# A change to a kernel

A Trainium2 kernel in raw Bass. Each change is traced through the code before it is run; then its result is given, and at the end why.

## The reference

~~~python
import numpy as np
import jax
import jax.numpy as jnp
def _softmax(x, axis=-1):
    return jax.nn.softmax(x, axis=axis)
def _gelu(x):
    return jax.nn.gelu(x, approximate=True)
def _silu(x):
    return jax.nn.silu(x)
def _sigmoid(x):
    return jax.nn.sigmoid(x)
def _layernorm(x, axis=-1, eps=1e-05):
    m = jnp.mean(x, axis=axis, keepdims=True)
    v = jnp.var(x, axis=axis, keepdims=True)
    return (x - m) / jnp.sqrt(v + eps)
def _scatter_add(tgt, idx, src, axis=0):
    return tgt.at[idx].add(src)
def _segment_sum(src, seg, n):
    return jax.ops.segment_sum(src, seg, n)
kernel_name = 'mk_xattn_seq_d1_seqx_r2_e184a8'
def setup_inputs(seed: int=0):
    np.random.seed(seed)
    _w = jnp.asarray
    def _rec_inputs():
        import jax
        import jax.numpy as jnp
        _rk = jax.random.key(seed)
        x = -0.0001108 + 0.9999 * jax.random.normal(jax.random.fold_in(_rk, 1), (2, 2048, 640), jnp.float32)
        _lenS = 2048 - jax.random.randint(jax.random.fold_in(_rk, 7), (2,), 0, max(1, 2048 // 4) + 1, jnp.int32)
        _lenS2 = 154 - jax.random.randint(jax.random.fold_in(_rk, 8), (2,), 0, max(1, 154 // 4) + 1, jnp.int32)
        _ctx_2048P = jax.random.normal(jax.random.fold_in(_rk, 11), (2, 16, 1024), jnp.float32)
        _ctx_2048c = jax.random.dirichlet(jax.random.fold_in(_rk, 511), 0.3 * jnp.ones((16,), jnp.float32), (2, 154))
        _ctx_2048t = jnp.einsum('bsk,bkd->bsd', _ctx_2048c, _ctx_2048P)
        _ctx_2048t = _ctx_2048t * jax.lax.rsqrt(jnp.mean(jnp.square(_ctx_2048t)) + 1e-12) * 0.953939
        ctx_2048 = -0.000395056 + 1.00006 * (_ctx_2048t + 0.3 * jax.random.normal(jax.random.fold_in(_rk, 611), (2, 154, 1024), jnp.float32))
        return (x, ctx_2048)
    x, ctx_2048 = _rec_inputs()
    def _L0_xattn_setup():
        import jax, jax.numpy as jnp
        import numpy as np
        NUM_HEADS = 20
        TEXT_LEN = 77
        IP_SCALE = 1.0
        def _attend(q, k, v, sm_scale):
            scores = jnp.einsum('bhsd,bhld->bhsl', q, k) * sm_scale
            probs = jax.nn.softmax(scores, axis=-1)
            return jnp.einsum('bhsl,bhld->bhsd', probs, v)
        def _split_heads(x, h):
            b, s, c = x.shape
            return x.reshape(b, s, h, c // h).transpose(0, 2, 1, 3)
        def _merge_heads(x):
            b, h, s, d = x.shape
            return x.transpose(0, 2, 1, 3).reshape(b, s, h * d)
        key = jax.random.key(seed)
        ks = jax.random.split(key, 8)
        B, S, C, CC, L = (8, 2048, 640, 1024, TEXT_LEN + 4)
        sd_q = 1.0 / np.sqrt(C)
        sd_kv = 1.0 / np.sqrt(CC)
        return {'hidden_states': jax.random.normal(ks[0], (B, S, C), jnp.float32), 'encoder_hidden_states': jax.random.normal(ks[1], (B, L, CC), jnp.float32), 'Wq': jax.random.normal(ks[2], (C, C), jnp.float32) * sd_q, 'Wk': jax.random.normal(ks[3], (C, CC), jnp.float32) * sd_kv, 'Wv': jax.random.normal(ks[4], (C, CC), jnp.float32) * sd_kv, 'Wk_ip': jax.random.normal(ks[5], (C, CC), jnp.float32) * sd_kv, 'Wv_ip': jax.random.normal(ks[6], (C, CC), jnp.float32) * sd_kv, 'Wo': jax.random.normal(ks[7], (C, C), jnp.float32) * sd_q, 'bo': jnp.zeros((C,), jnp.float32)}
    _L0_xattn_all = _L0_xattn_setup()
    _L0_xattn_in = {k: v for k, v in _L0_xattn_all.items() if k in ('Wq', 'Wk', 'Wv', 'Wk_ip', 'Wv_ip', 'Wo', 'bo')}
    del _L0_xattn_all
    return {'x': x, 'ctx_2048': ctx_2048, 'L0_xattn_Wq': _L0_xattn_in['Wq'], 'L0_xattn_Wk': _L0_xattn_in['Wk'], 'L0_xattn_Wv': _L0_xattn_in['Wv'], 'L0_xattn_Wk_ip': _L0_xattn_in['Wk_ip'], 'L0_xattn_Wv_ip': _L0_xattn_in['Wv_ip'], 'L0_xattn_Wo': _L0_xattn_in['Wo'], 'L0_xattn_bo': _L0_xattn_in['bo']}
def reference(x, ctx_2048, L0_xattn_Wq, L0_xattn_Wk, L0_xattn_Wv, L0_xattn_Wk_ip, L0_xattn_Wv_ip, L0_xattn_Wo, L0_xattn_bo):
    import jax
    import jax.numpy as jnp
    def _L0_xattn_ref(hidden_states, encoder_hidden_states, Wq, Wk, Wv, Wk_ip, Wv_ip, Wo, bo):
        import jax, jax.numpy as jnp
        import numpy as np
        NUM_HEADS = 20
        TEXT_LEN = 77
        IP_SCALE = 1.0
        def _attend(q, k, v, sm_scale):
            scores = jnp.einsum('bhsd,bhld->bhsl', q, k) * sm_scale
            probs = jax.nn.softmax(scores, axis=-1)
            return jnp.einsum('bhsl,bhld->bhsd', probs, v)
        def _split_heads(x, h):
            b, s, c = x.shape
            return x.reshape(b, s, h, c // h).transpose(0, 2, 1, 3)
        def _merge_heads(x):
            b, h, s, d = x.shape
            return x.transpose(0, 2, 1, 3).reshape(b, s, h * d)
        residual = hidden_states
        B, S, C = hidden_states.shape
        H = NUM_HEADS
        D = C // H
        sm_scale = 1.0 / jnp.sqrt(jnp.asarray(D, hidden_states.dtype))
        text = encoder_hidden_states[:, :TEXT_LEN, :]
        ip = encoder_hidden_states[:, TEXT_LEN:, :]
        q = _split_heads(hidden_states @ Wq.T, H)
        k = _split_heads(text @ Wk.T, H)
        v = _split_heads(text @ Wv.T, H)
        out_text = _merge_heads(_attend(q, k, v, sm_scale))
        k_ip = _split_heads(ip @ Wk_ip.T, H)
        v_ip = _split_heads(ip @ Wv_ip.T, H)
        out_ip = _merge_heads(_attend(q, k_ip, v_ip, sm_scale))
        out = out_text + IP_SCALE * out_ip
        out = out @ Wo.T + bo
        return out + residual
    x = _L0_xattn_ref(x, ctx_2048, L0_xattn_Wq, L0_xattn_Wk, L0_xattn_Wv, L0_xattn_Wk_ip, L0_xattn_Wv_ip, L0_xattn_Wo, L0_xattn_bo)
    return x
_drawn_inputs = setup_inputs
def setup_inputs(seed=0):
    import zlib
    import numpy as np
    out = dict(_drawn_inputs(seed))
    spreads = {'L0_xattn_bo': (0.0, 0.1)}
    factors = {}
    for name, (base, spread) in spreads.items():
        noise = np.random.default_rng([zlib.crc32(name.encode()), seed]).standard_normal(out[name].shape)
        drawn = base * np.exp(spread * noise) if base else spread * noise
        out[name] = jnp.asarray(drawn.astype(out[name].dtype))
    for name, factor in factors.items():
        out[name] = (out[name] * factor).astype(out[name].dtype)
    return out
~~~

## The kernel

This version passes the check below. Parts that the changes do not touch are left out, as marked.

~~~python
from contextlib import ExitStack
import numpy as np
import concourse.bass as bass
from concourse import mybir
ACT = mybir.ActivationFunctionType
ALU = mybir.AluOpType
AXIS = mybir.AxisListType
F32 = mybir.dt.float32
F32R = mybir.dt.float32r
P = 128
BATCHES, SEQ, C, CTX_C = 2, 2048, 640, 1024
HEADS, KEYS, BRANCHES = 20, 77, 2
D = C // HEADS
SCALE = float(np.float32(1.0) / np.sqrt(np.float32(D)))
GROUP = P // D
GROUPS = C // P
CTX_CHUNKS = CTX_C // P
N = 256
SUB = N // P
TILES = BATCHES * SEQ // N
STEPS = TILES // BATCHES
UNITS = TILES * GROUPS
BLK = GROUP * KEYS
SHIFT_ROW = 3 * D
STACK = SHIFT_ROW + BRANCHES
MAXES = SUB * BRANCHES
# ... lines 27 to 33 stand in the diff
        carry, c = divmod(c, GROUPS * BATCHES)
        self.t, self.c = t + carry, c
        self.batch, self.g = divmod(c, GROUPS)
        self.slot = c % 2
        self.fixed = isinstance(self.t, int)
    def plus(self, k):
        return Unit(self.t, self.c + k)
    def tile_plus(self, k):
        return Unit(self.t, self.c - self.g + k * GROUPS)
    def number(self, scale=1, plus=0):
        return self.t * (GROUPS * BATCHES * scale) + (self.c * scale + plus)
    def tile(self, scale=1, plus=0):
        return self.t * (BATCHES * scale) + (self.batch * scale + plus)
    def uses_of_slot(self, scale=1):
        return self.t * (GROUPS * BATCHES // 2 * scale) + (self.c // 2 + 1) * scale
    def exists(self):
        return not self.fixed or 0 <= self.t < STEPS
# ... lines 51 to 53 left out
def build(nc, x_d, ctx_d, wq_d, wk_d, wv_d, wo_d, bo_d, out_d):
    with ExitStack() as stack:
        def sbuf(name, shape, dt=F32, scope=stack):
            return scope.enter_context(nc.sbuf_tensor(name, shape, dt))
        def psum(name):
            return stack.enter_context(nc.psum_tensor(name, [P, 512], F32))
# ... lines 60 to 67 stand in the diff
        v = sbuf("v", [P, BRANCHES, BATCHES, C])
        bo = sbuf("bo", [P, GROUPS])
        ident = sbuf("ident", [P, P])
        sum_first = sbuf("sum_first", [P, D])
        sum_one = sbuf("sum_one", [P, 2 * D])
        low_rows = sbuf("low_rows", [P, 1])
        spread = sbuf("spread", [P, BRANCHES * GROUPS, GROUP, D], F32R)
        x_raw = sbuf("x_raw", [P, GROUPS, N])
        x_hi = sbuf("x_hi", [P, BATCHES, GROUPS, N], F32R)
        x_lo = sbuf("x_lo", [P, BATCHES, GROUPS, N], F32R)
        q_hi = sbuf("q_hi", [P, 2, N], F32R)
# ... lines 79 to 90 stand in the diff
        attn_lo = sbuf("attn_lo", [P, GROUPS, N], F32R)
        inv = sbuf("inv", [P, N])
        inv_hi = sbuf("inv_hi", [P, N], F32R)
        inv_parts = sbuf("inv_parts", [P, N], F32R)
        q_ps = psum("q_ps")
        x_ps = psum("x_ps")
        a_ps = [psum("a_ps0"), psum("a_ps1")]
        b_ps = [psum("b_ps0"), psum("b_ps1")]
# ... lines 99 to 110 stand in the diff
        consts = sem("consts")
        low_rows_done = sem("low_rows_done")
        shift_done = sem("shift_done")
# ... lines 114 to 122 stand in the diff
        q_acc = sem("q_acc")
        q_hi_done = sem("q_hi_done")
        q_top_done = sem("q_top_done")
        q_low_done = sem("q_low_done")
        q_third = [sem(f"q_third{s}") for s in range(2)]
        a_ready, a_drained = sem("a_ready"), sem("a_drained")
# ... lines 129 to 131 left out
        pv_drained = sem("pv_drained")
        inv_done = sem("inv_done")
        x_ready, x_drained = sem("x_ready"), sem("x_drained")
        attn_done = sem("attn_done")
        attn_hi_done, attn_lo_done = sem("attn_hi_done"), sem("attn_lo_done")
        res_loaded = sem("res_loaded")
# ... lines 138 to 144 stand in the diff
            def pair(t):
                for c in range(GROUPS * BATCHES):
                    emit(Unit(t, c))
            pair(0)
            with emit.engine.Fori(1, STEPS - 1) as t:
                pair(t)
            pair(STEPS - 1)
            for c in range(TAIL):
# ... lines 153 to 173 stand in the diff
                    sp.dma_start(q_stack[SHIFT_ROW + br:SHIFT_ROW + br + 1, u.slot].bitcast(F32),
                                 max_rows[br * GROUP:(br + 1) * GROUP, u.slot, :].bitcast(F32)).then_inc(max_in[u.slot], DMA)
            def store(u, m):
                wait(sp, x_drained, u.tile(X_ITEMS, GROUPS + m + 1))
                sp.dma_start(out_d[u.t, u.batch, :, m, :], res[:, m, :]).then_inc(stored, DMA)
            def third_block(u):
                wait(sp, q_top_done, u.number(1, 1))
                sp.dma_start(q_stack[2 * D:3 * D, u.slot].bitcast(F32),
                             q_stack[0:D, u.slot].bitcast(F32)).then_inc(q_third[u.slot], DMA)
            def emit(u):
# ... lines 184 to 186 left out
                    if tile.exists():
                        store(tile, m)
                if u.exists() and u.plus(1).exists():
                    maxima(u.plus(1))
                if u.exists() and u.plus(2).exists():
                    third_block(u.plus(2))
# ... lines 193 to 199 stand in the diff
                    sp.dma_start(x_raw[:], x_d[ahead.t, ahead.batch]).then_inc(x_loaded, DMA)
            third_block(Unit(0, 0))
            maxima(Unit(0, 0))
            third_block(Unit(0, 1))
            emit.engine = sp
            stages(emit)
            sp.wait_ge(stored, TILES * GROUPS * DMA)
        @block.gpsimd
        def _(pool):
            nc.gpsimd.memset(ident[:], 0.0).then_inc(consts, 1)
            pool.wait_ge(consts, 1)
            nc.gpsimd.affine_select(out=ident[:], in_=ident[:], compare_op=ALU.not_equal, fill=1.0, base=0,
                                    pattern=[[-1, P]], channel_multiplier=1).then_inc(consts, 1)
            nc.gpsimd.memset(sum_one[:], 0.0).then_inc(consts, 1)
            nc.gpsimd.memset(sum_first[:], 1.0).then_inc(consts, 1)
            pool.wait_ge(consts, 4)
            nc.gpsimd.memset(sum_one[:, D - 1:2 * D:HALF], 1.0).then_inc(consts, 1)
            for c in (0, HALF):
                nc.gpsimd.memset(sum_first[:, c + 1:c + BRANCHES * GROUPS], 0.0).then_inc(consts, 1)
            nc.gpsimd.memset(k_diag[:, 1].bitcast(F32), 0.0).then_inc(zeroed, 1)
            nc.gpsimd.memset(spread[:].bitcast(F32), 0.0).then_inc(consts, 1)
            for step, row in enumerate((0, HALF)):
                pool.wait_ge(consts, 8 + step)
                nc.gpsimd.affine_select(out=spread[:], in_=spread[:], compare_op=ALU.not_equal, fill=1.0, base=-row,
                                        pattern=[[-1, BRANCHES * GROUPS], [-D, GROUP], [0, D]],
                                        channel_multiplier=1).then_inc(consts, 1)
            def split_x(u):
                wait(pool, x_hi_done, u.tile(1, 1))
                nc.gpsimd.tensor_tensor(x_lo[:, u.batch], x_raw[:], x_hi[:, u.batch].bitcast(F32),
                                        ALU.subtract).then_inc(x_lo_done, 1)
# ... lines 230 to 235 left out
            def attn_low(u):
                wait(pool, attn_hi_done, u.number(1, 1))
                nc.gpsimd.tensor_tensor(attn_lo[:, u.g, :], attn[:, u.g, :], attn_hi[:, u.g, :].bitcast(F32),
                                        ALU.subtract).then_inc(attn_lo_done, 1)
            def emit(u):
                before, ahead = u.tile_plus(-1), u.tile_plus(1)
                if u.g == 0 and u.exists() and ahead.exists() and not (u.fixed and u.number() == 0):
                    split_x(ahead)
# ... lines 244 to 246 left out
                                        (add_branches, 4), (attn_low, 3), (attn_low, 4)]}.get(u.g, []):
                        step(before.plus(g))
            split_x(Unit(0, 0))
            split_x(Unit(0, GROUPS))
            emit.engine = pool
# ... lines 252 to 262 stand in the diff
                wait(act, q_low_done, u.number(1, -1))
                nc.scalar.activation(q_hi[:, u.slot, :], q_ps[:, 0:N], ACT.Copy).then_inc(q_hi_done, 1)
            def q_top(u, heads):
                wait(act, b_ready, u.number(GROUP, -GROUP))
                wait(act, q_hi_done, u.number(1, 1))
                for j in heads:
                    done = nc.scalar.activation(q_stack[0:D, u.slot, j, :],
                                                q_hi[j * D:(j + 1) * D, u.slot, :].bitcast(F32), ACT.Copy)
                    if j == GROUP - 1:
                        done.then_inc(q_top_done, 1)
            def exp(u, j):
                wait(act, b_ready, u.number(GROUP, j + 1))
                if j == 0:
                    wait(act, pv_ready, u.number())
                nc.scalar.activation(probs[0:KEYS, j, :], b_ps[j % 2][0:KEYS, :], ACT.Exp).then_inc(b_drained, 1)
            def keep_pv(u):
                wait(act, pv_ready, u.number(1, 1))
                wait(act, x_drained, u.tile(X_ITEMS, u.g + 1 - X_ITEMS))
                nc.scalar.activation(pv_sb[:, u.g, :], pv_ps[:], ACT.Copy).then_inc(pv_drained, 1)
            def split_x(u):
                wait(act, x_loaded, u.tile(DMA, DMA))
                wait(act, q_acc, u.number(1, -GROUPS))
                nc.scalar.activation(x_hi[:, u.batch], x_raw[:], ACT.Copy).then_inc(x_hi_done, 1)
            def attn_high(u):
                wait(act, attn_done, u.number(1, 1))
                nc.scalar.activation(attn_hi[:, u.g, :], attn[:, u.g, :], ACT.Copy).then_inc(attn_hi_done, 1)
            def emit(u):
# ... lines 290 to 305 left out
                    attn_parts(3, 4)
                if u.exists() and nxt.exists():
                    q_high(nxt)
                    q_top(nxt, range(GROUP))
                if u.g == 1:
# ... lines 311 to 348 stand in the diff
        def _(dve):
# ... lines 350 to 358 stand in the diff
            dve.wait_ge(shift_done, 1)
            for br in range(BRANCHES):
# ... lines 361 to 366 stand in the diff
                for j in range(GROUP):
                    rows = slice(j * D, (j + 1) * D)
                    done = nc.vector.tensor_tensor(q_stack[D:2 * D, u.slot, j, :], q_ps[rows, 0:N],
                                                   q_hi[rows, u.slot, :].bitcast(F32), ALU.subtract)
                done.then_inc(q_low_done, 1)
            def max_piece(u, k):
                item = u.number(A_ITEMS, k)
                sub, br = divmod(k, BRANCHES)
                wait(dve, a_ready, u.number(A_ITEMS, k + 1))
                bank = a_ps[(u.c * A_ITEMS + k) % 2]
                nc.vector.tensor_reduce(row_max[:, u.slot, sub, br * GROUP:(br + 1) * GROUP],
                                        bank[:, 0:BLK].rearrange("p (j n) -> p j n", j=GROUP), AXIS.X,
                                        ALU.max).then_inc(a_drained, 1)
            def max_turned(u):
                wait(dve, a_ready, u.number(A_ITEMS, A_ITEMS))
                wait(dve, max_in[u.slot], u.uses_of_slot(BRANCHES * DMA) - BRANCHES * DMA)
                nc.vector.tensor_copy(max_rows[:, u.slot, :],
                                      a_ps[(u.c * A_ITEMS + MAXES) % 2][0:BRANCHES * GROUP, 0:N]).then_inc(a_drained, 1)
            def invert_sums(u):
                wait(dve, pv_ready, u.number(1, GROUPS))
                wait(dve, x_ready, u.tile(X_ITEMS, GROUPS - X_ITEMS))
                nc.vector.reciprocal(inv[:], sum_ps[:, 0:N]).then_inc(inv_done, 1)
# ... lines 389 to 393 left out
            def normalise(u):
                wait(dve, x_ready, u.tile(X_ITEMS, u.g + 1))
                wait(dve, pv_drained, u.number(1, 1))
                wait(dve, attn_done, u.number(1, -1))
                nc.vector.tensor_tensor(scaled[:, u.slot, :], x_ps[:], pv_sb[:, u.g, :],
                                        ALU.mult).then_inc(x_drained, 1)
            def finish(u, m):
                wait(dve, x_ready, u.tile(X_ITEMS, GROUPS + m + 1))
                if m == 0:
                    wait(dve, res_loaded, u.tile(DMA, DMA))
                nc.vector.scalar_tensor_tensor(out=res[:, m, :], in0=x_ps[:, 0:N], scalar=bo[:, m:m + 1],
                                               in1=res[:, m, :], op0=ALU.add, op1=ALU.add).then_inc(x_drained, 1)
            def emit(u):
# ... lines 407 to 410 left out
                def end(what, k):
# ... lines 412 to 417 left out
                if u.g == 2:
                    end(normalise, 4)
                turn(2)
                turn(3)
                turn(MAXES)
# ... lines 423 to 426 left out
                if u.g == 1:
                    end(normalise, 2)
                if u.exists() and u.plus(2).exists():
                    q_low(u.plus(2))
                if u.g == 0:
                    end(normalise, 0)
                if u.g == 1:
# ... lines 434 to 468 stand in the diff
            stages(emit)
        @block.tensor
        def _(pe):
            def three_pass(out, hi, lo, moving_hi, moving_lo):
                steps = [(w, m, k) for w, m in ((hi, moving_hi), (lo, moving_hi), (hi, moving_lo)) for k in range(GROUPS)]
                for n, (w, m, k) in enumerate(steps):
                    yield lambda w=w, m=m, k=k, n=n: nc.tensor.matmul(
                        out, w(k), m(k), start=(n == 0), stop=(n == len(steps) - 1), skip_group_check=True)
            def project_q(u):
                cols = slice(u.g * P, (u.g + 1) * P)
                steps = list(three_pass(q_ps[:, 0:N], lambda k: wq_hi[:, k, cols], lambda k: wq_lo[:, k, cols],
                                        lambda k: x_hi[:, u.batch, k, :], lambda k: x_lo[:, u.batch, k, :]))
                def first():
                    if u.g == 0:
                        wait(pe, x_lo_done, u.tile(1, 1))
                    wait(pe, q_low_done, u.number())
                    steps[0]()
                return [first, *steps[1:-1], lambda: steps[-1]().then_inc(q_acc, 1)]
            def max_scores(u, k):
                sub, br = divmod(k, BRANCHES)
                if k == 0:
                    wait(pe, q_hi_done, u.number(1, 1))
                wait(pe, a_drained, u.number(A_ITEMS, k - 1))
                nc.tensor.matmul(a_ps[(u.c * A_ITEMS + k) % 2][:, 0:BLK], q_hi[:, u.slot, sub * P:(sub + 1) * P],
                                 k_diag[:, br, u.g, u.batch].rearrange("p j n -> p (j n)"),
                                 start=True, stop=True).then_inc(a_ready, 1)
            def turn_maxima(u):
                wait(pe, a_drained, u.number(A_ITEMS, MAXES))
                for sub in range(SUB):
                    done = nc.tensor.transpose(
                        a_ps[(u.c * A_ITEMS + MAXES) % 2][0:BRANCHES * GROUP, sub * P:(sub + 1) * P],
                        row_max[:, u.slot, sub, :], ident[:])
                done.then_inc(a_ready, 1)
            def scores(u, j):
                if j == 0:
                    wait(pe, q_low_done, u.number(1, 1))
                    wait(pe, q_third[u.slot], u.uses_of_slot(DMA))
                    wait(pe, max_in[u.slot], u.uses_of_slot(BRANCHES * DMA))
                wait(pe, b_drained, u.number(GROUP, j - 1))
                for br in range(BRANCHES):
                    done = nc.tensor.matmul(b_ps[j % 2][0:KEYS, br * N:(br + 1) * N],
                                            k_stack[0:STACK, br, u.g * GROUP + j, u.batch, :],
                                            q_stack[0:STACK, u.slot, j, :], start=True, stop=True)
                done.then_inc(b_ready, 1)
            def sums_and_pv(u):
                wait(pe, b_drained, u.number(GROUP, GROUP))
                if u.g == 0:
                    wait(pe, inv_done, u.tile(INV_STEPS, 1 - INV_STEPS))
                wait(pe, pv_drained, u.number())
                for br in range(BRANCHES):
                    c = BRANCHES * u.g + br
                    first = c == 0
# ... lines 521 to 525 left out
                for br in range(BRANCHES):
                    for j in range(GROUP):
                        h = u.g * GROUP + j
                        done = nc.tensor.matmul(pv_ps[j * D:(j + 1) * D, br * N:(br + 1) * N],
                                                v[:, br, u.batch, h * D:(h + 1) * D],
                                                probs[:, j, br * N:(br + 1) * N], start=True, stop=True)
                done.then_inc(pv_ready, 1)
            def spread_inverse(u):
# ... lines 534 to 536 left out
                for br in range(BRANCHES):
                    sel = spread[:, BRANCHES * u.g + br].rearrange("p j d -> p (j d)")
                    done = nc.tensor.matmul(x_ps[:, br * N:(br + 1) * N], sel, inv_parts[:], start=True, stop=True)
                done.then_inc(x_ready, 1)
            def project_out(u, m):
                cols = slice(m * P, (m + 1) * P)
                steps = list(three_pass(x_ps[:, 0:N], lambda k: wo_hi[:, k, cols], lambda k: wo_lo[:, k, cols],
# ... lines 544 to 549 stand in the diff
                def first_low():
                    if m == 0:
                        wait(pe, attn_lo_done, u.number(1, GROUPS))
                    steps[2 * GROUPS]()
                return [first, *steps[1:2 * GROUPS], first_low, *steps[2 * GROUPS + 1:-1],
                        lambda: steps[-1]().then_inc(x_ready, 1)]
            def emit(u):
# ... lines 557 to 587 left out
                find_max(MAXES)
# ... lines 589 to 591 left out
                run(out)
                if u.exists():
                    sums_and_pv(u)
                if u.g == 0:
                    spread_to(0)
                if u.g == 1:
# ... lines 598 to 646 stand in the diff
def kernel(x, ctx_2048, L0_xattn_Wq, L0_xattn_Wk, L0_xattn_Wv, L0_xattn_Wk_ip, L0_xattn_Wv_ip, L0_xattn_Wo, L0_xattn_bo):
    import concourse.bacc as bacc
# ... lines 649 to 655 stand in the diff
        "x_in": np.ascontiguousarray(x.reshape(BATCHES, STEPS, N, GROUPS, P).transpose(1, 0, 4, 3, 2)),
        "ctx_in": np.ascontiguousarray(ctx.reshape(BATCHES, BRANCHES, KEYS, CTX_CHUNKS, P).transpose(4, 3, 1, 0, 2)),
        "wq_in": chunked(L0_xattn_Wq),
        "wk_in": np.stack([chunked(L0_xattn_Wk), chunked(L0_xattn_Wk_ip)]),
        "wv_in": np.stack([chunked(L0_xattn_Wv), chunked(L0_xattn_Wv_ip)]),
        "wo_in": chunked(L0_xattn_Wo),
        "bo_in": np.ascontiguousarray(np.asarray(L0_xattn_bo).reshape(GROUPS, P).T),
    }
    nc = bacc.Bacc("TRN2", target_bir_lowering=False, num_devices=1)
    args = [nc.dram_tensor(name, a.shape, mybir.dt.from_np(a.dtype), kind="ExternalInput").ap()
            for name, a in arrays.items()]
    out = nc.dram_tensor("y_out", (STEPS, BATCHES, P, GROUPS, N), F32, kind="ExternalOutput").ap()
    build(nc, *args, out)
    y = run_bass_kernel_spmd(nc, [arrays], core_ids=[0]).results[0]["y_out"]
    return np.ascontiguousarray(y.transpose(1, 0, 4, 3, 2)).reshape(BATCHES, SEQ, C)
~~~

## The check

Each version is built for the chip and then run in the instruction-level simulator with its race detector on. The run must end, and the outputs must be finite and agree with the reference within bounds. A version can fail by a data race, a semaphore race, a deadlock, NaN or inf, wrong values, a read of memory that it has not written, or a refusal by the build. The simulator fills memory that was never written with NaN and refuses most reads of bytes that still belong to an earlier tile. The race detector takes semaphore waits and drains, with what follows from them, as order. Queue order serves between TensorE's matmuls and transposes, except in the row-tile case below; on another engine it does not order a compute instruction's write after an earlier compute instruction's read, whatever the distance. It also counts as data races, when nothing orders them, two engines on one PSUM bank and 32-partition quadrant, reads included; two matmuls from different row tiles of one tiling mode into one bank and quadrant; and two Pool instructions in which different Q7 cores both read or both write the same 16 partitions, the cores being counted from each operand's start partition. A wait on an engine's compute instruction covers its earlier compute instructions. Most reads of SBUF or PSUM bytes last written under another tensor's name are refused, padding included.

## Change 1, to the kernel above

~~~diff
--- before.py
+++ after.py
@@ -27,7 +27,7 @@
 A_ITEMS = MAXES + 1
 X_ITEMS = 2 * GROUPS
 HALF = D // 2
-V_COLS = C // 2
+PIECES = [(0, 1), (1, 2), (2, 4), (4, 6), (6, 8)]
 DMA = 16
 class Unit:
     def __init__(self, t, c):
@@ -60,8 +60,11 @@
         def sem(name):
             return stack.enter_context(nc.semaphore(name))
         wq_hi = sbuf("wq_hi", [P, GROUPS, C], F32R)
+        wo_hi = sbuf("wo_hi", [P, GROUPS, C], F32R)
+        with ExitStack() as raw:
+            wq_raw = sbuf("wq_raw", [P, GROUPS, C], scope=raw)
+            wo_raw = sbuf("wo_raw", [P, GROUPS, C], scope=raw)
         wq_lo = sbuf("wq_lo", [P, GROUPS, C], F32R)
-        wo_hi = sbuf("wo_hi", [P, GROUPS, C], F32R)
         wo_lo = sbuf("wo_lo", [P, GROUPS, C], F32R)
         k_stack = sbuf("k_stack", [P, BRANCHES, HEADS, BATCHES, KEYS], F32R)
         k_diag = sbuf("k_diag", [P, BRANCHES, GROUPS, BATCHES, GROUP, KEYS], F32R)
@@ -79,12 +82,14 @@
         q_stack = sbuf("q_stack", [P, 2, GROUP, N], F32R)
         row_max = sbuf("row_max", [P, 2, SUB, BRANCHES * GROUP])
         max_rows = sbuf("max_rows", [BRANCHES * GROUP, 2, N], F32R)
-        stage = [sbuf(f"stage{i}", [P, CTX_CHUNKS * C]) for i in range(2)]
+        stage = [sbuf(f"stage{i}", [P, CTX_CHUNKS * C]) for i in range(BRANCHES)]
         probs = stage[0][:, 0:GROUP * BRANCHES * N].rearrange("p (j n) -> p j n", j=GROUP)
         scaled = stage[0][:, GROUP * BRANCHES * N:][:, 0:2 * BRANCHES * N].rearrange("p (s n) -> p s n", s=2)
         pv_sb = stage[1][:, 0:GROUPS * BRANCHES * N].rearrange("p (g n) -> p g n", g=GROUPS)
         attn = stage[1][:, GROUPS * BRANCHES * N:][:, 0:GROUPS * N].rearrange("p (g n) -> p g n", g=GROUPS)
         res = stage[1][:, GROUPS * (BRANCHES + 1) * N:][:, 0:GROUPS * N].rearrange("p (g n) -> p g n", g=GROUPS)
+        v_chan = [stage[0][:, (GROUP + 2) * BRANCHES * N + br * GROUPS * BATCHES * KEYS:][:, 0:GROUPS * BATCHES * KEYS].rearrange("p (g n) -> p g n", g=GROUPS)
+                  for br in (0, 1)]
         with ExitStack() as before:
             ctx = sbuf("ctx", [P, CTX_CHUNKS, BRANCHES, BATCHES, KEYS], scope=before)
         attn_hi = sbuf("attn_hi", [P, GROUPS, N], F32R)
@@ -99,12 +104,11 @@
         pv_ps = psum("pv_ps")
         sum_ps = psum("sum_ps")
         x_loaded = sem("x_loaded")
-        wq_loaded = sem("wq_loaded")
-        ctx_loaded = sem("ctx_loaded")
+        wq_loaded, wo_loaded = sem("wq_loaded"), sem("wo_loaded")
         bo_loaded = sem("bo_loaded")
-        wk_loaded = [sem(f"wk_loaded{br}") for br in range(BRANCHES)]
-        wv_loaded = [sem(f"wv_loaded{br}") for br in range(BRANCHES)]
-        wo_loaded = sem("wo_loaded")
+        ctx_loaded = [sem(f"ctx_loaded{n}") for n in range(len(PIECES))]
+        wk_loaded = [[sem(f"wk_loaded{br}_{n}") for n in range(len(PIECES))] for br in range(BRANCHES)]
+        wv_loaded = [[sem(f"wv_loaded{br}_{n}") for n in range(len(PIECES))] for br in range(BRANCHES)]
         wq_hi_done, wq_lo_done = sem("wq_hi_done"), sem("wq_lo_done")
         wo_hi_done, wo_lo_done = sem("wo_hi_done"), sem("wo_lo_done")
         zeroed = sem("zeroed")
@@ -114,9 +118,11 @@
         k_acc = sem("k_acc")
         k_hi_done = sem("k_hi_done")
         k_lo_done = sem("k_lo_done")
-        k_copied = sem("k_copied")
+        k_copied = [sem(f"k_copied{n}") for n in range(2)]
         v_acc = sem("v_acc")
-        v_done = [sem(f"v_done{half}") for half in range(2)]
+        v_kept = [sem(f"v_kept{n}") for n in range(2)]
+        v_turned = sem("v_turned")
+        v_done = [sem(f"v_done{n}") for n in range(2)]
         v_zeroed = sem("v_zeroed")
         probs_zeroed = sem("probs_zeroed")
         x_hi_done, x_lo_done = sem("x_hi_done"), sem("x_lo_done")
@@ -138,7 +144,11 @@
         stored = sem("stored")
         INV_STEPS = 3
         K_ITEMS = BRANCHES * GROUPS
-        V_ITEMS = BRANCHES * BATCHES * (C // V_COLS)
+        k_banks = [a_ps, b_ps]
+        v_banks = [[pv_ps, sum_ps], b_ps]
+        turn_banks = [x_ps, pv_ps]
+        def group_cols(g):
+            return slice(g // 2 * BATCHES * KEYS, (g // 2 + 1) * BATCHES * KEYS)
         TAIL = GROUPS + 2
         block = stack.enter_context(nc.Block())
         def stages(emit):
@@ -153,21 +163,24 @@
                 emit(Unit(STEPS, c))
         @block.sync
         def _(sp):
+            def pieces(weights, br, loaded, with_ctx=False):
+                w = stage[br][:].rearrange("p (k c) -> p k c", k=CTX_CHUNKS)
+                for n, (first, end) in enumerate(PIECES):
+                    if with_ctx:
+                        sp.dma_start(ctx[:, first:end], ctx_d[:, first:end]).then_inc(ctx_loaded[n], DMA)
+                    sp.dma_start(w[:, first:end], weights[br, :, first:end]).then_inc(loaded[br][n], DMA)
+            pieces(wk_d, 0, wk_loaded, with_ctx=True)
+            pieces(wk_d, 1, wk_loaded)
+            sp.dma_start(wq_raw[:], wq_d).then_inc(wq_loaded, DMA)
             sp.dma_start(x_raw[:], x_d[0, 0]).then_inc(x_loaded, DMA)
-            sp.dma_start(stage[0][:, 0:GROUPS * C], wq_d).then_inc(wq_loaded, DMA)
-            sp.dma_start(ctx[:], ctx_d).then_inc(ctx_loaded, DMA)
-            sp.dma_start(stage[1][:], wk_d[0]).then_inc(wk_loaded[0], DMA)
             sp.dma_start(bo[:], bo_d).then_inc(bo_loaded, DMA)
-            sp.wait_ge(wq_lo_done, 1)
-            sp.dma_start(stage[0][:], wk_d[1]).then_inc(wk_loaded[1], DMA)
+            sp.wait_ge(k_acc, 1)
+            pieces(wv_d, 0, wv_loaded)
+            sp.wait_ge(k_acc, 2)
+            pieces(wv_d, 1, wv_loaded)
+            sp.dma_start(wo_raw[:], wo_d).then_inc(wo_loaded, DMA)
             sp.wait_ge(x_lo_done, 1)
             sp.dma_start(x_raw[:], x_d[0, 1]).then_inc(x_loaded, DMA)
-            sp.wait_ge(k_acc, GROUPS)
-            sp.dma_start(stage[1][:], wv_d[0]).then_inc(wv_loaded[0], DMA)
-            sp.wait_ge(k_acc, K_ITEMS)
-            sp.dma_start(stage[0][:], wv_d[1]).then_inc(wv_loaded[1], DMA)
-            sp.wait_ge(v_acc, V_ITEMS // 2)
-            sp.dma_start(stage[1][:, 0:GROUPS * C], wo_d).then_inc(wo_loaded, DMA)
             def maxima(u):
                 wait(sp, a_drained, u.number(A_ITEMS, A_ITEMS))
                 for br in range(BRANCHES):
@@ -193,7 +206,7 @@
                 if u.g == 1 and before.exists():
                     wait(sp, stored, before.tile(GROUPS * DMA))
                     if before.fixed and before.number() == 0:
-                        sp.wait_ge(wo_lo_done, 1)
+                        sp.wait_ge(v_acc, BRANCHES)
                     sp.dma_start(res[:], x_d[before.t, before.batch]).then_inc(res_loaded, DMA)
                 if u.g == 1 and u.exists() and ahead.exists():
                     wait(sp, x_lo_done, u.tile(1, 2))
@@ -252,11 +265,6 @@
             stages(emit)
         @block.scalar
         def _(act):
-            act.wait_ge(x_loaded, DMA)
-            nc.scalar.activation(x_hi[:, 0], x_raw[:], ACT.Copy).then_inc(x_hi_done, 1)
-            act.wait_ge(wq_loaded, DMA)
-            nc.scalar.activation(wq_hi[:], stage[0][:, 0:GROUPS * C].rearrange("p (k c) -> p k c", k=GROUPS),
-                                 ACT.Copy).then_inc(wq_hi_done, 1)
             def q_high(u):
                 wait(act, q_acc, u.number(1, 1))
                 wait(act, a_ready, u.number(A_ITEMS, -A_ITEMS))
@@ -311,38 +319,58 @@
                     attn_parts(0, 1)
                 if u.g == GROUPS - 1 and u.exists() and ahead.exists():
                     split_x(ahead)
-            act.wait_ge(zeroed, 2)
-            for item in range(K_ITEMS):
+                if u.fixed and u.number() in range(GROUPS):
+                    weight_high(wo_hi[:, u.g], wo_raw[:, u.g], wo_loaded, wo_hi_done)
+            def weight_high(hi, raw, loaded, done):
+                act.wait_ge(loaded, DMA)
+                nc.scalar.activation(hi, raw, ACT.Copy).then_inc(done, 1)
+            def keys_high(item):
                 br, g = divmod(item, GROUPS)
-                act.wait_ge(k_acc, item + 1)
+                act.wait_ge(k_acc, br + 1)
+                if g >= 2:
+                    act.wait_ge(k_lo_done, item - 1)
                 for j in range(GROUP):
                     rows = slice(j * D, (j + 1) * D)
                     done = nc.scalar.activation(
                         k_diag[rows, br, g, :, j, :],
-                        a_ps[item % 2][rows, 0:BATCHES * KEYS].rearrange("p (b n) -> p b n", b=BATCHES),
+                        k_banks[br][g % 2][rows, group_cols(g)].rearrange("p (b n) -> p b n", b=BATCHES),
                         ACT.Copy, scale=SCALE)
                 done.then_inc(k_hi_done, 1)
                 act.wait_ge(k_hi_done, item + 1)
                 for j in range(GROUP):
-                    nc.scalar.activation(k_stack[0:D, br, g * GROUP + j], k_diag[j * D:(j + 1) * D, br, g, :, j, :].bitcast(F32),
-                                         ACT.Copy).then_inc(k_copied, 1)
-                if item == 0:
-                    q_high(Unit(0, 0))
-                    q_top(Unit(0, 0), range(GROUP))
-            q_high(Unit(0, 1))
-            q_top(Unit(0, 1), range(GROUP))
+                    nc.scalar.activation(k_stack[0:D, br, g * GROUP + j],
+                                         k_diag[j * D:(j + 1) * D, br, g, :, j, :].bitcast(F32),
+                                         ACT.Copy).then_inc(k_copied[0], 1)
+            def keep_v(br):
+                act.wait_ge(v_acc, br + 1)
+                nc.scalar.activation(v_chan[br][:, 0::2],
+                                     v_banks[br][0][:, 0:3 * BATCHES * KEYS].rearrange("p (g n) -> p g n", g=3),
+                                     ACT.Copy).then_inc(v_kept[0], 1)
+            def place_v(item):
+                br, g = divmod(item, GROUPS)
+                act.wait_ge(v_turned, item + 1)
+                nc.scalar.activation(v[0:KEYS, br, :, g * P:(g + 1) * P],
+                                     turn_banks[0][0:KEYS, 0:BATCHES * P].rearrange("p (b c) -> p b c", b=BATCHES),
+                                     ACT.Copy).then_inc(v_done[0], 1)
+            act.wait_ge(zeroed, 2)
+            for item in range(GROUPS):
+                keys_high(item)
+            weight_high(wq_hi[:], wq_raw[:], wq_loaded, wq_hi_done)
+            split_x(Unit(0, 0))
+            for item in range(GROUPS, K_ITEMS):
+                keys_high(item)
+            keep_v(0)
+            q_high(Unit(0, 0))
+            q_top(Unit(0, 0), range(GROUP))
+            keep_v(1)
+            act.wait_ge(v_zeroed, 1)
+            for item in range(0, K_ITEMS, 2):
+                place_v(item)
+                if item == GROUPS - 1:
+                    q_high(Unit(0, 1))
+                    q_top(Unit(0, 1), range(GROUP))
             split_x(Unit(0, GROUPS))
-            act.wait_ge(v_zeroed, 1)
-            for item in range(0, V_ITEMS, 2):
-                br, b, half = item // 4, item // 2 % 2, item % 2
-                act.wait_ge(v_acc, item + 1)
-                nc.scalar.activation(v[0:KEYS, br, b, half * V_COLS:(half + 1) * V_COLS],
-                                     b_ps[half][0:KEYS, 0:V_COLS], ACT.Copy).then_inc(v_done[half], 1)
-            act.wait_ge(wo_loaded, DMA)
-            nc.scalar.activation(wo_hi[:], stage[1][:, 0:GROUPS * C].rearrange("p (k c) -> p k c", k=GROUPS),
-                                 ACT.Copy).then_inc(wo_hi_done, 1)
             act.wait_ge(probs_zeroed, 1)
-            act.wait_ge(wo_lo_done, 1)
             emit.engine = act
             stages(emit)
         @block.vector
@@ -350,9 +378,6 @@
             nc.vector.memset(k_diag[:, 0].bitcast(F32), 0.0).then_inc(zeroed, 1)
             nc.vector.memset(k_stack[SHIFT_ROW:STACK].bitcast(F32), 1.0).then_inc(shift_done, 1)
             nc.vector.memset(v[64:P], 0.0).then_inc(v_zeroed, 1)
-            dve.wait_ge(wq_hi_done, 1)
-            nc.vector.tensor_tensor(wq_lo[:], stage[0][:, 0:GROUPS * C].rearrange("p (k c) -> p k c", k=GROUPS),
-                                    wq_hi[:].bitcast(F32), ALU.subtract).then_inc(wq_lo_done, 1)
             dve.wait_ge(consts, 2)
             nc.vector.tensor_reduce(low_rows[:], ident[:].rearrange("p (j d) -> p j d", j=GROUP)[:, :, HALF:], AXIS.XY,
                                     ALU.add, negate=True).then_inc(low_rows_done, 1)
@@ -361,6 +386,9 @@
                 pick = ident[SHIFT_ROW:STACK, SHIFT_ROW + br:SHIFT_ROW + br + 1]
                 nc.vector.tensor_scalar(k_stack[SHIFT_ROW:STACK, br], k_stack[SHIFT_ROW:STACK, br].bitcast(F32),
                                         pick, -1.0, ALU.mult, ALU.mult).then_inc(shift_done, 1)
+            def weight_low(hi, raw, lo, hi_done, count, done):
+                dve.wait_ge(hi_done, count)
+                nc.vector.tensor_tensor(lo, raw, hi.bitcast(F32), ALU.subtract).then_inc(done, 1)
             def q_low(u):
                 wait(dve, q_hi_done, u.number(1, 1))
                 wait(dve, b_ready, u.number(GROUP, -GROUP))
@@ -434,35 +462,49 @@
                     end(normalise, 3)
                 for m in {2: (0, 1), 3: (2,), 4: (3,)}.get(u.g, ()):
                     end(finish, m)
-            for item in range(K_ITEMS):
+                if u.fixed and u.number() in range(GROUPS):
+                    weight_low(wo_hi[:, u.g], wo_raw[:, u.g], wo_lo[:, u.g], wo_hi_done, u.g + 1, wo_lo_done)
+            def keys_low(item):
                 br, g = divmod(item, GROUPS)
                 dve.wait_ge(k_hi_done, item + 1)
                 for j in range(GROUP):
                     rows = slice(j * D, (j + 1) * D)
                     done = nc.vector.scalar_tensor_tensor(
                         out=k_stack[2 * D:3 * D, br, g * GROUP + j],
-                        in0=a_ps[item % 2][rows, 0:BATCHES * KEYS].rearrange("p (b n) -> p b n", b=BATCHES),
+                        in0=k_banks[br][g % 2][rows, group_cols(g)].rearrange("p (b n) -> p b n", b=BATCHES),
                         scalar=SCALE, in1=k_diag[rows, br, g, :, j, :].bitcast(F32), op0=ALU.mult, op1=ALU.subtract)
                 done.then_inc(k_lo_done, 1)
                 for j in range(GROUP):
                     nc.vector.tensor_copy(k_stack[D:2 * D, br, g * GROUP + j],
-                                          k_diag[j * D:(j + 1) * D, br, g, :, j, :].bitcast(F32)).then_inc(k_copied, 1)
-                if item == 0:
-                    q_low(Unit(0, 0))
+                                          k_diag[j * D:(j + 1) * D, br, g, :, j, :].bitcast(F32)).then_inc(k_copied[1], 1)
+            def keep_v(br):
+                dve.wait_ge(v_acc, br + 1)
+                nc.vector.tensor_copy(v_chan[br][:, 1::2],
+                                      v_banks[br][1][:, 0:2 * BATCHES * KEYS].rearrange("p (g n) -> p g n", g=2)
+                                      ).then_inc(v_kept[1], 1)
+            def place_v(item):
+                br, g = divmod(item, GROUPS)
+                dve.wait_ge(v_turned, item + 1)
+                nc.vector.tensor_copy(v[0:KEYS, br, :, g * P:(g + 1) * P],
+                                      turn_banks[1][0:KEYS, 0:BATCHES * P].rearrange("p (b c) -> p b c", b=BATCHES)
+                                      ).then_inc(v_done[1], 1)
+            for item in range(GROUPS):
+                keys_low(item)
+            weight_low(wq_hi[:], wq_raw[:], wq_lo[:], wq_hi_done, 1, wq_lo_done)
+            for item in range(GROUPS, K_ITEMS):
+                keys_low(item)
+            keep_v(0)
+            q_low(Unit(0, 0))
+            nc.vector.memset(probs[64:P], 0.0).then_inc(probs_zeroed, 1)
             for k in range(MAXES):
                 max_piece(Unit(0, 0), k)
             max_turned(Unit(0, 0))
-            q_low(Unit(0, 1))
+            keep_v(1)
             dve.wait_ge(v_zeroed, 1)
-            for item in range(1, V_ITEMS, 2):
-                br, b, half = item // 4, item // 2 % 2, item % 2
-                dve.wait_ge(v_acc, item + 1)
-                nc.vector.tensor_copy(v[0:KEYS, br, b, half * V_COLS:(half + 1) * V_COLS],
-                                      b_ps[half][0:KEYS, 0:V_COLS]).then_inc(v_done[half], 1)
-            nc.vector.memset(probs[64:P], 0.0).then_inc(probs_zeroed, 1)
-            dve.wait_ge(wo_hi_done, 1)
-            nc.vector.tensor_tensor(wo_lo[:], stage[1][:, 0:GROUPS * C].rearrange("p (k c) -> p k c", k=GROUPS),
-                                    wo_hi[:].bitcast(F32), ALU.subtract).then_inc(wo_lo_done, 1)
+            for item in range(1, K_ITEMS, 2):
+                place_v(item)
+                if item == GROUPS - 2:
+                    q_low(Unit(0, 1))
             dve.wait_ge(bo_loaded, DMA)
             dve.wait_ge(low_rows_done, 1)
             emit.engine = dve
@@ -544,6 +586,8 @@
                                         lambda k: attn_hi[:, k, :], lambda k: attn_lo[:, k, :]))
                 def first():
                     if m == 0:
+                        if u.fixed and u.number() == 0:
+                            pe.wait_ge(wo_lo_done, GROUPS)
                         wait(pe, attn_hi_done, u.number(1, GROUPS))
                     wait(pe, x_drained, u.tile(X_ITEMS, GROUPS + m))
                     steps[0]()
@@ -598,49 +642,51 @@
                     spread_to(3)
                 if u.g == 2 and before.exists():
                     run(project_out(before, 1))
-            def project_k(item):
+            def project_ctx(banks, weights_loaded, br, pieces, done_sem):
+                w = stage[br][:].rearrange("p (k c) -> p k c", k=CTX_CHUNKS)
+                for n in pieces:
+                    pe.wait_ge(ctx_loaded[n], DMA)
+                    pe.wait_ge(weights_loaded[br][n], DMA)
+                    for k in range(*PIECES[n]):
+                        for g in range(GROUPS):
+                            done = nc.tensor.matmul(banks[g % 2][:, group_cols(g)], w[:, k, g * P:(g + 1) * P],
+                                                    ctx[:, k, br].rearrange("p b n -> p (b n)"), start=(k == 0),
+                                                    stop=(k == CTX_CHUNKS - 1), skip_group_check=True)
+                    if k == CTX_CHUNKS - 1:
+                        done.then_inc(done_sem, 1)
+            def turn_v(item):
                 br, g = divmod(item, GROUPS)
-                if item % GROUPS == 0:
-                    pe.wait_ge(wk_loaded[br], DMA)
+                pe.wait_ge(v_kept[g % 2], br + 1)
                 if item >= 2:
-                    pe.wait_ge(k_lo_done, item - 1)
-                wk = stage[(br + 1) % 2][:].rearrange("p (k c) -> p k c", k=CTX_CHUNKS)
-                for k in range(CTX_CHUNKS):
-                    done = nc.tensor.matmul(a_ps[item % 2][:, 0:BATCHES * KEYS], wk[:, k, g * P:(g + 1) * P],
-                                            ctx[:, k, br].rearrange("p b n -> p (b n)"),
-                                            start=(k == 0), stop=(k == CTX_CHUNKS - 1))
-                done.then_inc(k_acc, 1)
-            def project_v(item):
-                br, b, half = item // 4, item // 2 % 2, item % 2
-                if item % 4 == 0:
-                    pe.wait_ge(wv_loaded[br], DMA)
-                if item >= 2:
-                    pe.wait_ge(v_done[half], item // 2)
-                wv = stage[(br + 1) % 2][:].rearrange("p (k c) -> p k c", k=CTX_CHUNKS)
-                for k in range(CTX_CHUNKS):
-                    done = nc.tensor.matmul(b_ps[half][0:KEYS, 0:V_COLS], ctx[:, k, br, b, :],
-                                            wv[:, k, half * V_COLS:(half + 1) * V_COLS],
-                                            start=(k == 0), stop=(k == CTX_CHUNKS - 1))
-                done.then_inc(v_acc, 1)
+                    pe.wait_ge(v_done[item % 2], item // 2)
+                for b in range(BATCHES):
+                    done = nc.tensor.transpose(turn_banks[item % 2][0:KEYS, b * P:(b + 1) * P],
+                                               v_chan[br][:, g, b * KEYS:(b + 1) * KEYS], ident[:])
+                done.then_inc(v_turned, 1)
+            early, middle, late = (0, 1, 2), (3,), (4,)
+            for br in range(BRANCHES):
+                project_ctx(k_banks[br], wk_loaded, br, early + middle + late, k_acc)
+            project_ctx(v_banks[0], wv_loaded, 0, early + middle + late, v_acc)
             pe.wait_ge(wq_lo_done, 1)
             for step in project_q(Unit(0, 0)):
                 step()
-            pe.wait_ge(ctx_loaded, DMA)
-            for item in range(K_ITEMS):
-                project_k(item)
-            pe.wait_ge(k_hi_done, K_ITEMS)
             pe.wait_ge(k_lo_done, K_ITEMS)
+            project_ctx(v_banks[1], wv_loaded, 1, early, v_acc)
+            for k in range(MAXES):
+                max_scores(Unit(0, 0), k)
+            project_ctx(v_banks[1], wv_loaded, 1, middle, v_acc)
+            pe.wait_ge(consts, 10)
+            turn_maxima(Unit(0, 0))
+            project_ctx(v_banks[1], wv_loaded, 1, late, v_acc)
+            for item in range(GROUPS):
+                turn_v(item)
             for step in project_q(Unit(0, 1)):
                 step()
-            for k in range(MAXES):
-                max_scores(Unit(0, 0), k)
-            pe.wait_ge(consts, 10)
-            turn_maxima(Unit(0, 0))
-            for item in range(V_ITEMS):
-                project_v(item)
-            for half in range(2):
-                pe.wait_ge(v_done[half], V_ITEMS // 2)
-            pe.wait_ge(k_copied, K_ITEMS * BRANCHES * GROUP)
+            for item in range(GROUPS, K_ITEMS):
+                turn_v(item)
+            for n in range(2):
+                pe.wait_ge(v_done[n], K_ITEMS // 2)
+                pe.wait_ge(k_copied[n], K_ITEMS * GROUP)
             pe.wait_ge(shift_done, 1 + BRANCHES)
             emit.engine = pe
             stages(emit)
@@ -649,7 +695,7 @@
     from concourse.bass_utils import run_bass_kernel_spmd
     def chunked(w):
         w = np.asarray(w)
-        return np.ascontiguousarray(w.T.reshape(w.shape[1] // P, P, w.shape[0]).transpose(1, 0, 2)).reshape(P, -1)
+        return np.ascontiguousarray(w.T.reshape(w.shape[1] // P, P, w.shape[0]).transpose(1, 0, 2))
     x = np.asarray(x)
     ctx = np.asarray(ctx_2048)
     arrays = {
~~~

### Trace

1. Hunks in order.
- `V_COLS` is replaced by `PIECES`, five ranges over the 8 context chunks.
- `wq_raw` and `wo_raw` are scoped and freed, then `wq_lo` and `wo_lo` are allocated.
- `v_chan[br]` are new views in `stage[0]`.
- Load semaphores become one per piece; `k_copied`, `v_kept`, `v_done` are pairs; `v_turned` is new.
- `k_banks`, `v_banks`, `turn_banks`, `group_cols` map groups to PSUM.
- SP loads in pieces; the first `res` load waits on `v_acc` 2.
- ACT and DVE get `weight_high/low`, `keys_high/low`, `keep_v`, `place_v` and a new prologue order.
- `project_out` waits on `wo_lo_done` 5.
- PE gets `project_ctx` (k outer, g inner) and `turn_v`.
- `chunked` returns a 3-D array.

2. PSUM layout of `project_ctx`. The output is `banks[g % 2][:, group_cols(g)]`, 154 columns per group. Bank 0 holds g=0 at 0:154, g=2 at 154:308, g=4 at 308:462. Bank 1 holds g=1 at 0:154, g=3 at 154:308. All fit in 512 columns, on all 128 partitions.

3. Do the groups in one bank keep their partial sums? The flag is `start=(k == 0)`, and the loop is `for k` outside `for g`. The Trainium skill, "PSUM — Partial Sum Buffer", states that a first matmul clears the written-bits of the whole 2 KiB bank on the quadrants it writes, and that a matmul without the flag overwrites where the bit is clear. It also states that matmuls complete in program order.
- k=0, bank 0: g=0 clears and sets 0:154. g=2 clears the bank and sets 154:308. g=4 clears again and sets 308:462.
- k=0, bank 1: g=1 sets 0:154. g=3 clears and sets 154:308.
- k=1: g=0, g=1, g=2 find clear bits and overwrite chunk 0's product. g=3 and g=4 add.
- k=4 and k=7: all five add.
Groups 0, 1, 2 end with the sum over chunks 1 to 7 only. `skip_group_check=True` is passed, and the simulator follows the bits. This holds for all four calls: K and V, both branches. Heads 0 to 11 lose one eighth of the contraction, an error near 0.35 of a standard deviation in K and V.

4. Can that turn non-finite? Every column read was written by a matmul. `max_scores` uses `k_diag` and `scores` uses `k_stack`, both made from the same truncated K, so the subtracted maximum still matches and `Exp` stays bounded. The values are finite and wrong.

5. Aliased weights. `wq_raw`, `wo_raw` and `wq_lo`, `wo_lo` have equal shapes and equal order, so each low part covers its own raw tensor. `wq_raw` is written by DMA under that name. ACT reads it after `wq_loaded`. DVE reads it and writes `wq_lo` over the same elements after `wq_hi_done` 1. PE waits `wq_lo_done` 1. For `wo`, unit g (numbers 0 to 4) touches slice g alone; DVE waits `wo_hi_done` g+1, so `wo_raw[:, g]` is read before `wo_lo[:, g]` renames it. `project_out` for tile 0 waits for 5. The aliasing adds no SBUF space.

6. `stage` reuse. `wv[0]` goes into `stage[0]` after `k_acc` 1, `wv[1]` into `stage[1]` after `k_acc` 2, each raised by the last matmul reading that buffer. `v_chan` spans 3072:3842 and 3842:4612 of 5120, clear of `probs` 0:2048 and `scaled` 2048:3072. `keep_v(0)` on both engines waits `v_acc` 1, the end of PE's reads of `stage[0]`. The `probs[64:P]` memset follows that wait on DVE. The `res` load waits `v_acc` 2. The removed ACT wait on `wo_lo_done` guarded `stage[1]`; `keep_pv` now follows ACT's own `v_acc` 2 wait in `keep_v(1)`.

7. Two engines on one K bank? DVE item i waits `k_hi_done` i+1. ACT item 2 (`a_ps0`) waits `k_lo_done` 1, which is item 0 finished. Item 4 waits 3. Items 5 and 6 open `b_ps0`, `b_ps1` after `k_acc` 2. Item 9 (`b_ps0`) waits 8, covering item 7. The only overlap is with item i-1, in the other bank. PE rewrites `b_ps` and `a_ps` after `pe.wait_ge(k_lo_done, K_ITEMS)`, which also covers the `k_diag` writes through `k_hi_done` 10.

8. V banks and turns. ACT reads bank 0 and DVE bank 1 in `keep_v`.
- Item 0 writes `x_ps` after `v_kept[0]` 1.
- Item 1 writes `pv_ps`; ACT's read of it is covered by item 0's wait, and its data by `v_kept[1]` 1.
- Item 4 waits `v_done[0]` 2 (items 0, 2).
- Item 5 waits `v_kept[0]` 2 and `v_done[1]` 2; item 6 waits `v_kept[1]` 2, so `b_ps` is free before `scores`.
- Item 9 waits `v_done[1]` 4.
Final counts are `v_done` 5 each and `k_copied` 10 × 4 = 40 each, matching the waits. The transposes take [128, 77] fp32 SBUF to [77, 128] PSUM with `ident`, after `consts` 10. Both `place_v` writes over rows 64:77 follow `v_zeroed`.

9. A cycle of waits? `project_q(Unit(0, 0))` needs `wq_lo_done` and `x_lo_done` 1, which come after K items 0 to 4 only. ACT's `keep_v(1)` needs `v_acc` 2; on the way PE needs `q_hi_done` 1, issued earlier on ACT, and `a_drained` 4 from DVE's `max_piece`, issued before DVE's `keep_v(1)`. DVE's `q_low(Unit(0, 1))` comes after `place_v(3)` and needs `q_hi_done` 2. That needs `place_v(4)` and `q_acc` 2; PE item 4 needs only `v_done[0]` 2, and `project_q(Unit(0, 1))` needs `q_low_done` 1. Item 7 needs `place_v(5)`, which follows `q_low`. Every wait is reachable. `split_x(Unit(0, 0))` passes -5 for `q_acc`; the `wait` helper is left out.

10. Semaphores and shapes. Each piece has its own semaphore, incremented once by 16. The second `x_raw` load is issued after `x_lo_done` 1, so 16 and 32 on `x_loaded` are unambiguous. `weights[br, :, first:end]` is [128, n, 640], matching `w[:, first:end]`; `wq_d` is [128, 5, 640], matching `wq_raw`. About 22 semaphores are added against the 256 on the core, of which some are reserved.

11. Weighing. Steps 5 to 10 found no race, deadlock, unwritten read or illegal operand in the printed lines. Step 3 is certain on every schedule: interleaved groups with `start=(k == 0)` in a shared bank drop chunk 0 for g=0, 1, 2 in K and V. The forecast is a run that ends with finite outputs that miss the reference bounds.

Verdict before the run: it gives wrong values (chance of passing: 3 in 100).

### Result

The version gave wrong values.

~~~text
output 0 (2, 2048, 640): relative error 1.840e-01 (under 2e-2 is asked for); farthest at (0, 126, 611): 1.3118751049041748 for 0.21653521060943604
~~~

## Trying a fix

Step 3 found this fault. Relative error 1.840e-01 with finite outputs fits `start=(k == 0)` on all five groups: chunk 0 is lost for g = 0, 1, 2 in K and V. One start per bank, on g = 0 and g = 1, is needed; all four calls share that line.

~~~diff
--- before.py
+++ after.py
@@ -651,5 +651,5 @@
                         for g in range(GROUPS):
                             done = nc.tensor.matmul(banks[g % 2][:, group_cols(g)], w[:, k, g * P:(g + 1) * P],
-                                                    ctx[:, k, br].rearrange("p b n -> p (b n)"), start=(k == 0),
+                                                    ctx[:, k, br].rearrange("p b n -> p (b n)"), start=(k == 0 and g < 2),
                                                     stop=(k == CTX_CHUNKS - 1), skip_group_check=True)
                     if k == CTX_CHUNKS - 1:
~~~

At k = 0, g = 0 and g = 1 clear their banks on all four quadrants; g = 2, 3 and 4 then meet clear bits in their own columns and overwrite. From k = 1 every group adds, so all eight chunks count. Waits, addresses and space are unchanged. The split calls for V branch 1 start only in `early`, and `max_scores` uses other banks. A smaller value error hidden behind this one is the remaining risk, and looks slight. Chance of passing: 93 in 100.

The patched version passed the check.

The run confirms that one start per bank restores values within the bounds; the patched version was not run on a chip. This cures the fault: it adds no wait and gives up nothing of the piecewise loads or the k-outer order. No other printed place needs mending. In the try, "all four calls" is false: `project_ctx` is called six times, for four projections, though all share the mended line. The waits and aliases were not tested alone.

## Why change 1 failed

The deciding rule comes from the Trainium skill, "PSUM — Partial Sum Buffer": a starting matmul clears the written-bits of the whole bank on its quadrants, and a later matmul without the flag overwrites where its bit is clear. The earlier `project_k` finished all 8 chunks of one item before the next start, which protected it. The page reports the overwrite as measured on trn2 with no error raised, so a chip would be harmed too.

The trace in hindsight. Step 3 decided it and holds, apart from one false phrase, "all four calls": `project_ctx` is called six times (two for K, one for V branch 0, three for V branch 1), making four projections. Step 10's "About 22 semaphores" recounts to 24: 4 + 8 + 8 for the loads, 1 for `k_copied`, 2 for `v_kept`, 1 for `v_turned`; the step's check against the core's 256, of which some are reserved, holds. Step 7's "The only overlap is with item i-1" is false for items 5 and 6: ACT takes them with no `k_lo_done` wait of their own, so by the waits item 5 can also meet DVE's item 3, and item 6 its items 3 and 4. Those read `a_ps` while items 5 and 6 read `b_ps`, so the step's finding of no two engines on one bank stands. Step 9 rested on the left-out `wait` helper, steps 5 and 6 partly on left-out `emit` lines. The patched version differs in one line, which settles the alias, wait and build doubts for the check only. The trace named no second fault, and the run showed none.

To carry over. When a change reorders matmul loops so that several accumulation groups are open in one PSUM bank and quadrant, walk the first two trips of the contraction and check that, while those groups are open, only the first matmul issued into each bank and quadrant carries the start flag, and that the groups sharing it use disjoint columns. On trn2, zeroing the region with VectorE first and giving no matmul the flag serves as well.
